# A change to a kernel

A Trainium2 kernel in raw Bass. Each change is traced through the code before it is run; then its result is given, and at the end why.

## The inputs

From the reference program:

~~~python
kernel_name = 'mk_rec_standalone_d1_rec_r8_1d18ba'
~~~

The reference program's inputs, by name, type and shape:

~~~text
r_X: int32 [2048, 39]
L0_rec_emb_table: float32 [39000, 64]
L0_rec_WQ: float32 [3, 64, 64]
L0_rec_WK: float32 [3, 64, 64]
L0_rec_WV: float32 [3, 64, 64]
L0_rec_WR: float32 [3, 64, 64]
L0_rec_W1: float32 [2496, 512]
L0_rec_b1: float32 [512]
L0_rec_W2: float32 [512, 256]
L0_rec_b2: float32 [256]
L0_rec_W3: float32 [256, 1]
L0_rec_b3: float32 [1]
L0_rec_Wlin: float32 [2496, 1]
~~~

## The kernel

This version passes the check below.

~~~python
import itertools
from contextlib import ExitStack
import concourse.bass as bass
from concourse import mybir
F32 = mybir.dt.float32
F32R = mybir.dt.float32r
I32 = mybir.dt.int32
ALU = mybir.AluOpType
ACTF = mybir.ActivationFunctionType
AX = mybir.AxisListType
def autoint(nc, X, table, WQ, WK, WV, WR, W1, b1, W2, b2, W3, b3, Wlin, out):
    BATCH, F = X.shape
    VOCAB = table.shape[0] // F
    D = table.shape[1]
    L = WQ.shape[0]
    H = 2
    DH = D // H
    N1, N2 = W1.shape[1], W2.shape[1]
    TB = 128
    TILES = BATCH // TB
    NP = TB // 2
    UP = 8
    C = UP * F
    UL = NP // UP
    NU = L * UL
    TOTAL = TILES * NU
    XC = NP * F
    FC = (F + 1) // 2
    LASTW = (F - 2 * (FC - 1)) * D
    BK = 4
    NB = FC // BK
    ER = 10
    HF = H * F
    FOLDS = (F - 1).bit_length()
    KR = 64 + F
    W = 512
    KC = N1 // 128
    EAT = W - TB
    G = UP
    SR = 256
    YR = HF + D
    VS = 3
    PS = 2
    XS = 5
    EXP_AT, PV_AT, NEW_AT = 1, 2, 3
    LEAD = 2
    STEPS = TOTAL + NEW_AT + 1
    H1T_AT = FC - 1
    L2_PARTS = [range(0, KC // 2)] + [range(c, c + 1) for c in range(KC // 2, KC)]
    L2_AT = H1T_AT + 1
    CONVERT_AHEAD = 2
    CR = 3
    WS = 4
    L2_LAST = L2_AT + len(L2_PARTS) - 1
    SUM_AT = 0
    W3_AT = 2
    NEXT = 17
    FIELDS_AT = [2, 2, 2, 2, 2, 2, 2, 2, 1, 2, 0, 2, 0, 2, 2, 0, 2, 2, 2, 0, 2, 2, 2, 2]
    FIRST_FIELDS_AT = [10] + 9 * [2] + [1, 2, 1, 2, 2, 1, 2]
    SHUFFLE_AT = {8: 0, 10: 1, 12: 2, 15: 3, 19: 4}
    LAG = NU - NEXT
    GATHERED = list(itertools.accumulate(FIELDS_AT[NEXT:] + FIELDS_AT[:NEXT]))
    FIRST_GATHERED = list(itertools.accumulate(FIRST_FIELDS_AT))
    def chunk_steps(gathered, first, start):
        steps = []
        for n in range(FC):
            ready = first + next(i for i, done in enumerate(gathered) if done >= min(2 * n + 2, F)) + 1
            steps.append(max(ready, steps[-1] + 1 if steps else start))
        return steps
    CHUNK_STEPS = chunk_steps(GATHERED, -LAG, -3)
    FIRST_CHUNK_STEPS = chunk_steps(FIRST_GATHERED, 0, 0)
    def chunk_at(s):
        if s in FIRST_CHUNK_STEPS:
            return 1, FIRST_CHUNK_STEPS.index(s)
        for t in (s // NU + 1, s // NU + 2):
            at = s - (t - 1) * NU
            if 1 < t < TILES and at in CHUNK_STEPS:
                return t, CHUNK_STEPS.index(at)
        return None
    def fields_at(s):
        if s < len(FIRST_GATHERED):
            return 1, range(FIRST_GATHERED[s] - FIRST_FIELDS_AT[s], FIRST_GATHERED[s])
        t, i = (s + LAG) // NU + 1, (s + LAG) % NU
        n = FIELDS_AT[s % NU]
        return (t, range(GATHERED[i] - n, GATHERED[i])) if 1 < t < TILES else (t, range(0))
    ctx = ExitStack()
    with ctx:
        def sb(name, shape, dt=F32):
            return ctx.enter_context(nc.sbuf_tensor(name, shape, dt))
        def bank(name):
            return ctx.enter_context(nc.psum_tensor(name, [128, W], F32))
        def sem(name):
            return ctx.enter_context(nc.semaphore(name))
        ident = sb("ident", [128, 128])
        ones_c = sb("ones_c", [128, 1])
        w_hi = sb("w_hi", [128, L, 3 * 128], F32R)
        w_lo = sb("w_lo", [128, L, 3 * 128], F32R)
        w1_hi = sb("w1_hi", [128, FC, N1], F32R)
        w1_lo = sb("w1_lo", [128, FC, N1], F32R)
        w2 = sb("w2", [128, KC, N2])
        b1_b = sb("b1_b", [128, N1])
        b2_b = sb("b2_b", [128, N2])
        w3_b = sb("w3_b", [128, N2])
        b3_b = sb("b3_b", [128, 1])
        wl_in = sb("wl_in", [F, 2, D])
        wl = sb("wl", [128, F])
        idx_in = sb("idx_in", [128, TILES, F], I32)
        f_off = sb("f_off", [128, F], I32)
        idx_t = sb("idx_t", [128, 2, F], I32)
        emb = sb("emb", [128, ER, 2 * D])
        embT = sb("embT", [128, 2, FC, TB])
        c_hi = sb("c_hi", [128, CR, TB], F32R)
        c_lo = sb("c_lo", [128, CR, TB], F32R)
        xs = sb("xs", [128, 2, XC])
        w1_in = xs[:, 1, 0:WS * N1].rearrange("q (s n) -> q s n", n=N1)
        x_hi = sb("x_hi", [128, XS, C], F32R)
        x_lo = sb("x_lo", [128, XS, C], F32R)
        w_all = embT[:, 1].rearrange("q c b -> q (c b)")[:, 0:L * (3 * 128 + D)].rearrange("q (l c) -> q l c", l=L)
        yv = sb("yv", [128, L, UP, YR])
        v_sb = sb("v_sb", [KR, VS, H, G, DH])
        v_x = sb("v_x", [KR, VS, G, DH])
        mx = sb("mx", [KR, G, H])
        sd = sb("sd", [KR, G, H, F])
        pe_sb = sd
        den = sb("den", [KR, G, H])
        rd = sb("rd", [KR, G, H])
        pn = sb("pn", [KR, PS, G, H, 64])
        pt = sb("pt", [KR, G, 2, F])
        red = sb("red", [128, TILES * NP])
        w_in = red[0:D, 0:2 * L * D].rearrange("q (k d) -> q k d", d=D)
        wT = red[0:D, 2 * L * D:4 * L * D].rearrange("q (k d) -> q k d", d=D)
        h1 = sb("h1", [128, N1])
        h1T = sb("h1T", [128, KC, 128])
        h2 = sb("h2", [128, N2])
        h2w = sb("h2w", [128, N2])
        dnn = sb("dnn", [128, TILES])
        att_o = sb("att_o", [128, TILES])
        dnn_o = sb("dnn_o", [128, TILES])
        tot = sb("tot", [128, TILES])
        y_out = sb("y_out", [TILES, 128])
        X0, X1, Ob, Mb = (bank(n) for n in ("X0", "X1", "Ob", "Mb"))
        XB = [X0, X1]
        SV = ctx.enter_context(nc.psum_tensor("SV", [128, 4 * W], F32))
        sv_regions = SV[0:KR, :].rearrange("q (g w) -> q g w", w=SR)
        sv_scores = sv_regions[:, :, 0:HF].rearrange("q g (h f) -> q g h f", f=F)
        sv_values = sv_regions[:, :, HF:HF + D].rearrange("q g (h c) -> q h g c", c=DH)
        ld_w = sem("ld_w")
        ld_i = sem("ld_i")
        ld_d = sem("ld_d")
        pre_pool = sem("pre_pool")
        pre_dve = sem("pre_dve")
        pre_pe = sem("pre_pe")
        weights_ready = sem("weights_ready")
        ld_w1 = [sem(f"ld_w1_{k}") for k in range(WS)]
        w1_hi_ready = sem("w1_hi_ready")
        w1_lo_ready = sem("w1_lo_ready")
        c_hi_ready = sem("c_hi_ready")
        c_lo_ready = sem("c_lo_ready")
        idx_ready = sem("idx_ready")
        idx_copied = sem("idx_copied")
        gathered = [sem(f"gathered{k}") for k in range(2 * ER)]
        first_tr_ps = sem("first_tr_ps")
        first_embT = sem("first_embT")
        tr_ps = sem("tr_ps")
        embT_ready = sem("embT_ready")
        shuffled = sem("shuffled")
        l1_ps = sem("l1_ps")
        h1_ready = sem("h1_ready")
        h1T_ps = sem("h1T_ps")
        h1T_ready = sem("h1T_ready")
        l2_ps = sem("l2_ps")
        h2_ready = sem("h2_ready")
        h2w_ready = sem("h2w_ready")
        lin_mult = sem("lin_mult")
        lin_sum = sem("lin_sum")
        dchain = sem("dchain")
        xh_ready = sem("xh_ready")
        xl_ready = sem("xl_ready")
        y_ps = sem("y_ps")
        y_ready = sem("y_ready")
        sv_ps = sem("sv_ps")
        v_ready = sem("v_ready")
        v_moved = [sem(f"v_moved{k}") for k in range(VS)]
        mx_ready = sem("mx_ready")
        sd_ready = sem("sd_ready")
        e_ready = sem("e_ready")
        den_ready = sem("den_ready")
        rd_ready = sem("rd_ready")
        pn_ready = sem("pn_ready")
        t_ps = sem("t_ps")
        pt_ready = sem("pt_ready")
        o_ps = sem("o_ps")
        x_new = sem("x_new")
        fin_pe = sem("fin_pe")
        fin_dve = sem("fin_dve")
        fin_act = sem("fin_act")
        stored = sem("stored")
        LD_W = 16 * (2 + 2 * L + 2 * L + 2)
        LD_D = 16 * 5
        block = ctx.enter_context(nc.Block())
        def regions(j):
            return slice(j * (G // 2), (j + 1) * (G // 2))
        def landed(eng, t, f):
            at = f % (2 * ER)
            eng.wait_ge(gathered[at], 16 * (t * len(range(at, F, 2 * ER)) + f // (2 * ER) + 1))
        def chunk_count(t, n):
            return (t - 1) * FC + n + 1
        def layer_of(u):
            return (u % NU) // UL
        def tile_step(s):
            return s // NU, s % NU
        def outputs(u):
            return u // NU * (NU - UL) + min(u % NU + 1, NU - UL)
        def last_outputs(u):
            return u // NU * UL + max(u % NU + 1 - (NU - UL), 0)
        def x_buffer(l):
            return min(l, 1)
        def weighted_outputs(u):
            return xs[:, 1, layer_cols(u)].rearrange("q (p f) -> q p f", f=F)
        def converted_at(s):
            t, n = tile_step(s + CONVERT_AHEAD + 1)
            return (t, n) if n < FC and t < TILES else None
        def chunk_embedded(eng, t, n):
            if t > 0:
                eng.wait_ge(embT_ready, chunk_count(t, n))
            else:
                eng.wait_ge(first_embT, n // BK + 1)
        def layer_cols(u):
            return slice((u % UL) * C, (u % UL + 1) * C)
        def x_pair(u, e, p):
            at = (u % UL) * C + p * F
            return xs[64 * e:64 * e + D, x_buffer(layer_of(u)), at:at + F]
        def at_least(eng, semaphore, value):
            if value > 0:
                eng.wait_ge(semaphore, value)
        @block.sync
        def _(sp):
            sp.dma_start(idx_in[:], X.rearrange("(t p) f -> p t f", p=TB)).then_inc(ld_i, 16)
            sp.dma_start(w_in[:, 0:L, :], WQ.rearrange("l d c -> d l c")).then_inc(ld_w, 16)
            sp.dma_start(w_in[:, L:2 * L, :], WK.rearrange("l d c -> d l c")).then_inc(ld_w, 16)
            sp.wait_ge(pre_pool, 1)
            for l in range(L):
                for e in range(2):
                    lo = 64 * e
                    sp.dma_start(w_all[lo:lo + D, l, 256 + lo:256 + lo + D], WR[l]).then_inc(ld_w, 16)
                    sp.dma_start(w_all[lo:lo + D, l, 384:384 + D], WV[l]).then_inc(ld_w, 16)
            for e in range(2):
                sp.dma_start(wl_in[:, e, :], Wlin.rearrange("(f d) o -> f (d o)", f=F)).then_inc(ld_w, 16)
            sp.dma_start(w2[:], W2.rearrange("(c p) n -> p c n", p=128)).then_inc(ld_d, 16)
            sp.dma_start(b1_b[:], b1[None, :].to_broadcast([128, N1])).then_inc(ld_d, 16)
            sp.dma_start(b2_b[:], b2[None, :].to_broadcast([128, N2])).then_inc(ld_d, 16)
            sp.dma_start(w3_b[:], W3.rearrange("n o -> o n").to_broadcast([128, N2])).then_inc(ld_d, 16)
            sp.dma_start(b3_b[:], b3[None, :].to_broadcast([128, 1])).then_inc(ld_d, 16)
            for n in range(FC):
                w = LASTW if n == FC - 1 else 128
                at_least(sp, w1_lo_ready, n - WS + 1)
                sp.dma_start(w1_in[0:w, n % WS, :], W1[n * 128:n * 128 + w, :]).then_inc(ld_w1[n % WS], 16)
            for u in range(TOTAL):
                sp.wait_ge(v_ready, 2 * (u + 1))
                for b in range(2):
                    lo, hi = 64 * b, 64 * (1 - b)
                    sp.dma_start(v_x[hi:hi + F, u % VS, :, :], v_sb[lo:lo + F, u % VS, 1 - b, :, :]).then_inc(v_moved[u % VS], 16)
            sp.wait_ge(fin_act, 1)
            sp.dma_start(out.rearrange("(t p) o -> t (p o)", p=128), y_out[:]).then_inc(stored, 16)
            sp.wait_ge(stored, 16)
        def shuffle(eng, t, k, e, odd):
            n = BK - 1 if odd and k == NB - 1 else BK
            src = embT[64 * odd:64 * odd + D, t % 2, k * BK:k * BK + n, NP * e:NP * (e + 1)]
            dst = xs[64 * e:64 * e + D, 0, :].rearrange("q (p f) -> q f p", f=F)
            f0 = 2 * BK * k + odd
            return eng.tensor_copy(dst[:, f0:f0 + 2 * (n - 1) + 1:2, :], src)
        @block.gpsimd
        def _(pool):
            nc.gpsimd.memset(w_all, 0.0).then_inc(pre_pool, 1)
            nc.gpsimd.iota(f_off[:], pattern=[[VOCAB, F]], base=0, channel_multiplier=0).then_inc(pre_pool, 1)
            nc.gpsimd.memset(ident[:], 0.0).then_inc(pre_pool, 1)
            pool.wait_ge(pre_pool, 3)
            nc.gpsimd.affine_select(out=ident[:], in_=ident[:], compare_op=ALU.not_equal, fill=1.0, base=0,
                                    pattern=[[-1, 128]], channel_multiplier=1).then_inc(pre_pool, 1)
            nc.gpsimd.memset(pn[:], 0.0).then_inc(pre_pool, 1)
            def gather(t, f):
                n = f // 2
                if f == 0:
                    nc.gpsimd.tensor_copy(idx_t[:, t % 2, :], idx_in[:, t, :]).then_inc(idx_copied, 1)
                    pool.wait_ge(idx_copied, t + 1)
                before = t * FC + n - ER
                if f % 2 == 0 and 0 <= before < FC:
                    pool.wait_ge(first_tr_ps, before // BK + 1)
                elif f % 2 == 0 and before >= FC:
                    pool.wait_ge(tr_ps, before - FC + 1)
                nc.gpsimd.indirect_dma_start(
                    out=emb[:, n % ER, f % 2 * D:(f % 2 + 1) * D], out_offset=None, in_=table,
                    in_offset=bass.IndirectOffsetOnAxis(ap=idx_t[:, t % 2, f:f + 1], axis=0),
                ).then_inc(gathered[f % (2 * ER)], 16)
            def shuffle_for(t, k):
                pool.wait_ge(embT_ready, (t - 1) * FC + BK * (k + 1))
                pool.wait_ge(sv_ps, 2 * ((t - 1) * NU + UL))
                pool.wait_ge(xl_ready, (t - 1) * NU + UL)
                for e in range(2):
                    for odd in range(2):
                        pool.wait_ge(shuffled, t * NB * 4 + k * 4 + e * 2 + odd)
                        shuffle(nc.gpsimd, t, k, e, odd).then_inc(shuffled, 1)
                pool.wait_ge(shuffled, t * NB * 4 + k * 4 + 4)
            pool.wait_ge(idx_ready, 1)
            for f in range(F):
                gather(0, f)
            pool.wait_ge(first_tr_ps, NB)
            for s in range(TOTAL):
                t, ts = tile_step(s)
                at_least(pool, o_ps, s - PV_AT)
                for f in fields_at(s)[1]:
                    gather(fields_at(s)[0], f)
                shuffles = ts in SHUFFLE_AT and t + 1 < TILES
                if shuffles:
                    for back in range(min(4, s + 1)):
                        for f in fields_at(s - back)[1]:
                            landed(pool, fields_at(s - back)[0], f)
                    shuffle_for(t + 1, SHUFFLE_AT[ts])
        @block.tensor
        def _(pe):
            pe.wait_ge(pre_pool, 5)
            pe.wait_ge(ld_w, LD_W)
            for k in range(2 * L):
                nc.tensor.transpose(X0[0:D, k * D:(k + 1) * D], w_in[:, k, :], ident[0:D, 0:D])
            nc.tensor.transpose(X1[0:128, 0:F], wl_in[:].rearrange("f e d -> f (e d)"),
                                ident[0:F, 0:F]).then_inc(pre_pe, 1)
            pe.wait_ge(pre_dve, 1)
            for l in range(L):
                for h in range(H):
                    for e in range(2):
                        last = nc.tensor.matmul([Ob, Mb][h][64 * e:64 * e + D, l * D:(l + 1) * D],
                                                wT[DH * h:DH * (h + 1), L + l, :],
                                                wT[DH * h:DH * (h + 1), l, :], start=True, stop=True)
            last.then_inc(pre_pe, 1)
            pe.wait_ge(weights_ready, 1)
            pe.wait_ge(ld_d, LD_D)
            def first_embedding(k):
                at_least(pe, first_embT, k)
                for c in range(BK):
                    n = k * BK + c
                    w = LASTW if n == FC - 1 else 128
                    for f in range(2 * n, min(2 * n + 2, F)):
                        landed(pe, 0, f)
                    last = nc.tensor.transpose(Mb[0:w, c * 128:(c + 1) * 128], emb[:, n % ER, 0:w], ident[:])
                last.then_inc(first_tr_ps, 1)
            def embedding(t, n, alone):
                w = LASTW if n == FC - 1 else 128
                for f in range(2 * n, min(2 * n + 2, F)):
                    landed(pe, t, f)
                at_least(pe, embT_ready, chunk_count(t, n) - 1)
                nc.tensor.matmul(Ob[0:w, EAT:EAT + TB], emb[:, n % ER, 0:w], ident[:], start=alone, stop=True,
                                 is_transpose=True, skip_group_check=True).then_inc(tr_ps, 1)
            def first_layer(t, n):
                i = t * FC + n
                pe.wait_ge(c_lo_ready, i + 1)
                if n == 0:
                    at_least(pe, h2_ready, t)
                nc.tensor.matmul(Mb[:], c_lo[:, i % CR, :], w1_hi[:, n, :], start=(n == 0), stop=False)
                nc.tensor.matmul(Mb[:], c_hi[:, i % CR, :], w1_lo[:, n, :], start=False, stop=False)
                return nc.tensor.matmul(Mb[:], c_hi[:, i % CR, :], w1_hi[:, n, :], start=False, stop=(n == FC - 1))
            def dense(t, s):
                if s < FC - 1:
                    last = first_layer(t, s + 1)
                    if s == FC - 2:
                        last.then_inc(l1_ps, 1)
                elif s == H1T_AT:
                    pe.wait_ge(h1_ready, t + 1)
                    for c in range(KC):
                        last = nc.tensor.transpose(Mb[:, c * 128:(c + 1) * 128], h1[:, c * 128:(c + 1) * 128], ident[:])
                    last.then_inc(h1T_ps, 1)
                elif s <= L2_LAST:
                    pe.wait_ge(h1T_ready, t + 1)
                    for c in L2_PARTS[s - L2_AT]:
                        last = nc.tensor.matmul(Mb[:, 0:N2], h1T[:, c, :], w2[:, c, :], start=(c == 0), stop=(c == KC - 1))
                    if s == L2_LAST:
                        last.then_inc(l2_ps, 1)
                elif t + 1 < TILES:
                    first_layer(t + 1, 0)
            def product(out_ps, l, at, slot):
                nc.tensor.matmul(out_ps, w_hi[:, l, at:at + 128], x_lo[:, slot, :], start=True, stop=False)
                nc.tensor.matmul(out_ps, w_lo[:, l, at:at + 128], x_hi[:, slot, :], start=False, stop=False)
                return nc.tensor.matmul(out_ps, w_hi[:, l, at:at + 128], x_hi[:, slot, :], start=False, stop=True)
            def transposes(u, j):
                for g in range(G // 2):
                    last = nc.tensor.transpose(XB[j][0:KR, g * 128:g * 128 + KR],
                                               pn[:, u % PS, j * (G // 2) + g, :, :].rearrange("q h f -> q (h f)")[:, 0:KR],
                                               ident[0:KR, 0:KR])
                last.then_inc(t_ps, 1)
            def scores(u):
                l = layer_of(u)
                for j in range(2):
                    at_least(pe, v_ready, 2 * (u - 1) + j + 1)
                    for pp in range(2):
                        for e, b in ((0, 0), (1, 1), (0, 1), (1, 0)):
                            p = 4 * j + 2 * pp + b
                            at = ((2 * j + e) * 2 + pp) * SR
                            last = nc.tensor.matmul(SV[64 * b:64 * b + F, at:at + YR], x_pair(u, e, p),
                                                    yv[64 * e:64 * e + D, l, p, :],
                                                    start=True, stop=True, skip_group_check=True)
                    last.then_inc(sv_ps, 1)
            def attended(u):
                pe.wait_ge(v_moved[u % VS], 32 * (u // VS + 1))
                for p in range(UP):
                    j, pp, b = p // 4, p % 4 // 2, p % 2
                    if p % 4 == 0:
                        pe.wait_ge(pt_ready, 2 * u + j + 1)
                    for e in range(2):
                        g = (2 * j + e) * 2 + pp
                        for h in range(H):
                            lo, po = 64 * h, 64 * e + DH * h
                            v = v_sb[lo:lo + F, u % VS, h, g, :] if b == h else v_x[lo:lo + F, u % VS, g, :]
                            last = nc.tensor.matmul(Ob[po:po + DH, p * F:(p + 1) * F], v, pt[lo:lo + F, g, b, :],
                                                    start=False, stop=True, skip_group_check=True)
                last.then_inc(o_ps, 1)
            for k in range(NB):
                first_embedding(k)
            pe.wait_ge(first_embT, NB)
            pe.wait_ge(w1_lo_ready, FC)
            first_layer(0, 0)
            for s in range(STEPS):
                t, ts = tile_step(s)
                u = s - PV_AT
                if s < TOTAL:
                    pe.wait_ge(xl_ready, s + 1)
                    for h in range(H):
                        at_least(pe, pt_ready, 2 * (u - 1) + h + 1)
                        product(XB[h][:, 0:C], layer_of(s), h * 128, s % XS).then_inc(y_ps, 1)
                    dense(t, ts)
                if 0 < u <= TOTAL:
                    if layer_of(u - 1) == L - 1:
                        pe.wait_ge(lin_mult, last_outputs(u - 1))
                    else:
                        pe.wait_ge(x_new, outputs(u - 1))
                if 0 <= u < TOTAL:
                    if chunk_at(s - 1):
                        pe.wait_ge(embT_ready, chunk_count(*chunk_at(s - 1)))
                    product(Ob[:, 0:C], layer_of(u), 256, u % XS)
                if chunk_at(s):
                    embedding(*chunk_at(s), u < 0)
                if 0 <= u < TOTAL:
                    pe.wait_ge(pn_ready, u + 1)
                    for j in range(2):
                        pe.wait_ge(y_ready, min(2 * s + j + 1, 2 * TOTAL))
                        transposes(u, j)
                if s < TOTAL:
                    pe.wait_ge(y_ready, 2 * s + 2)
                    scores(s)
                if 0 <= u < TOTAL:
                    attended(u)
            pe.wait_ge(lin_sum, TILES * UL)
            for t in range(TILES):
                for e in range(2):
                    lo = 64 * e
                    last = nc.tensor.matmul(X0[lo:lo + NP, t:t + 1], red[lo:lo + D, t * NP:(t + 1) * NP],
                                            ones_c[lo:lo + D, :], start=True, stop=True)
            last.then_inc(fin_pe, 1)
            pe.wait_ge(fin_dve, 2)
            nc.tensor.transpose(X1[0:TILES, 0:128], tot[:], ident[:]).then_inc(fin_pe, 1)
        @block.scalar
        def _(act):
            def first_embedding(k):
                act.wait_ge(first_tr_ps, k + 1)
                n = BK - 1 if k == NB - 1 else BK
                last = nc.scalar.copy(embT[:, 0, k * BK:k * BK + n, :].rearrange("q c b -> q (c b)"), Mb[:, 0:n * 128])
                if n < BK:
                    last = nc.scalar.copy(embT[0:LASTW, 0, k * BK + n, :], Mb[0:LASTW, n * 128:])
                last.then_inc(first_embT, 1)
            def evacuate_embedding(t, n):
                w = LASTW if n == FC - 1 else 128
                act.wait_ge(tr_ps, chunk_count(t, n))
                nc.scalar.copy(embT[0:w, t % 2, n, :], Ob[0:w, EAT:EAT + TB]).then_inc(embT_ready, 1)
            def split_high(u):
                if u % NU < UL:
                    act.wait_ge(shuffled, (u // NU + 1) * NB * 4)
                else:
                    act.wait_ge(x_new, outputs(u - UL))
                at_least(act, o_ps, u - XS + 1)
                nc.scalar.copy(x_hi[:, u % XS, :], xs[:, x_buffer(layer_of(u)), layer_cols(u)]).then_inc(xh_ready, 1)
            def convert_high(t, n):
                i = t * FC + n
                w = LASTW if n == FC - 1 else 128
                chunk_embedded(act, t, n)
                if i >= CR:
                    at_least(act, o_ps, (i - CR) // FC * NU + (i - CR) % FC - PV_AT)
                    act.wait_ge(c_lo_ready, i - CR + 1)
                nc.scalar.copy(c_hi[0:w, i % CR, :], embT[0:w, t % 2, n, :]).then_inc(c_hi_ready, 1)
            act.wait_ge(weights_ready, 1)
            for k in range(NB):
                for n in range(k * BK, (k + 1) * BK):
                    w = LASTW if n == FC - 1 else 128
                    act.wait_ge(ld_w1[n % WS], 16 * (n // WS + 1))
                    nc.scalar.copy(w1_hi[0:w, n, :], w1_in[0:w, n % WS, :]).then_inc(w1_hi_ready, 1)
                first_embedding(k)
                if k == 0:
                    for n in range(CONVERT_AHEAD + 1):
                        convert_high(0, n)
            for u in range(LEAD):
                split_high(u)
            for s in range(STEPS):
                t, ts = tile_step(s)
                u = s - NEW_AT
                if 0 <= u < TOTAL and layer_of(u) < L - 1:
                    act.wait_ge(o_ps, u + 1)
                    if layer_of(u) == 0:
                        at_least(act, lin_sum, (u // NU - 1) * UL + u % UL + 1)
                    nc.scalar.activation(xs[:, 1, layer_cols(u)], Ob[:, 0:C], ACTF.Relu).then_inc(x_new, 1)
                if chunk_at(s - 1):
                    at_least(act, o_ps, s - PV_AT)
                    evacuate_embedding(*chunk_at(s - 1))
                if s + LEAD < TOTAL:
                    split_high(s + LEAD)
                if s < TOTAL:
                    at_least(act, sv_ps, 2 * s)
                    for h in range(H):
                        act.wait_ge(y_ps, 2 * s + h + 1)
                        nc.scalar.copy(yv[:, layer_of(s), :, h * F:(h + 1) * F],
                                       XB[h][:, 0:C].rearrange("q (p f) -> q p f", f=F)).then_inc(y_ready, 1)
                u = s - EXP_AT
                if 0 <= u < TOTAL:
                    at_least(act, pn_ready, u)
                    act.wait_ge(sd_ready, 2 * u + 2)
                    nc.scalar.activation(pe_sb[:], sd[:], ACTF.Exp).then_inc(e_ready, 1)
                    at_least(act, o_ps, u - VS + 1)
                    for j in range(2):
                        nc.scalar.copy(v_sb[:, u % VS, :, regions(j), :], sv_values[:, :, regions(j), :]).then_inc(v_ready, 1)
                if s < TOTAL and ts == H1T_AT:
                    act.wait_ge(h1T_ps, t + 1)
                    nc.scalar.activation(h1T[:].rearrange("q k b -> q (k b)"), Mb[:], ACTF.Relu).then_inc(h1T_ready, 1)
                u = s - PV_AT
                if 0 <= u < TOTAL:
                    at_least(act, o_ps, u)
                    for j in range(2):
                        act.wait_ge(t_ps, 2 * u + j + 1)
                        nc.scalar.copy(pt[:, j * (G // 2):(j + 1) * (G // 2), :, :].rearrange("q g b f -> q (g b) f"),
                                       XB[j][0:KR, :].rearrange("q (n f) -> q n f", f=64)[:, :, 0:F]).then_inc(pt_ready, 1)
                if converted_at(s):
                    convert_high(*converted_at(s))
            act.wait_ge(fin_pe, 2)
            nc.scalar.activation(y_out[:], X1[0:TILES, 0:128], ACTF.Sigmoid).then_inc(fin_act, 1)
        @block.vector
        def _(dve):
            nc.vector.memset(SV[:], 0.0)
            nc.vector.memset(ones_c[:], 1.0)
            nc.vector.memset(w1_hi[LASTW:, FC - 1, :].bitcast(F32), 0.0)
            nc.vector.memset(w1_lo[LASTW:, FC - 1, :].bitcast(F32), 0.0)
            dve.wait_ge(ld_i, 16)
            dve.wait_ge(pre_pool, 2)
            nc.vector.tensor_tensor(idx_in[:], idx_in[:],
                                    f_off[:, None, :].to_broadcast([128, TILES, F]), ALU.add).then_inc(idx_ready, 1)
            dve.wait_ge(pre_pe, 1)
            nc.vector.tensor_copy(wl[:], X1[:, 0:F])
            nc.vector.tensor_copy(red[0:D, 2 * L * D:4 * L * D], X0[0:D, 0:2 * L * D]).then_inc(pre_dve, 1)
            for l in range(L):
                nc.vector.tensor_copy(yv[:, l, :, HF:YR], w_all[:, l:l + 1, 384:384 + D].to_broadcast([128, UP, D]))
            dve.wait_ge(pre_pe, 2)
            for e in range(2):
                lo = 64 * e
                for h in range(H):
                    last = nc.vector.tensor_copy(
                        w_all[lo:lo + D, :, h * 128 + lo:h * 128 + lo + D],
                        [Ob, Mb][h][lo:lo + D, 0:L * D].rearrange("q (l d) -> q l d", l=L))
            last.then_inc(dchain, 1)
            dve.wait_ge(dchain, 1)
            nc.vector.tensor_copy(w_hi[:], w_all[:, :, 0:384]).then_inc(dchain, 1)
            dve.wait_ge(dchain, 2)
            nc.vector.tensor_tensor(w_lo[:], w_all[:, :, 0:384], w_hi[:], ALU.subtract).then_inc(weights_ready, 1)
            dve.wait_ge(ld_d, LD_D)
            def split_low(u):
                dve.wait_ge(xh_ready, u + 1)
                nc.vector.tensor_tensor(x_lo[:, u % XS, :], xs[:, x_buffer(layer_of(u)), layer_cols(u)], x_hi[:, u % XS, :],
                                        ALU.subtract).then_inc(xl_ready, 1)
            def convert_low(t, n):
                i = t * FC + n
                w = LASTW if n == FC - 1 else 128
                dve.wait_ge(c_hi_ready, i + 1)
                nc.vector.tensor_tensor(c_lo[0:w, i % CR, :], embT[0:w, t % 2, n, :], c_hi[0:w, i % CR, :],
                                        ALU.subtract).then_inc(c_lo_ready, 1)
            for k in range(NB):
                for n in range(k * BK, (k + 1) * BK):
                    w = LASTW if n == FC - 1 else 128
                    dve.wait_ge(w1_hi_ready, n + 1)
                    nc.vector.tensor_tensor(w1_lo[0:w, n, :], w1_in[0:w, n % WS, :], w1_hi[0:w, n, :],
                                            ALU.subtract).then_inc(w1_lo_ready, 1)
                dve.wait_ge(first_embT, k + 1)
                if k == 0:
                    for n in range(CONVERT_AHEAD + 1):
                        convert_low(0, n)
                for e in range(2):
                    for odd in range(2):
                        shuffle(nc.vector, 0, k, e, odd).then_inc(shuffled, 1)
            for u in range(LEAD):
                split_low(u)
            def weighted(u):
                dve.wait_ge(o_ps, u + 1)
                if chunk_at(u + PV_AT):
                    dve.wait_ge(embT_ready, chunk_count(*chunk_at(u + PV_AT)))
                nc.vector.scalar_tensor_tensor(out=weighted_outputs(u),
                                               in0=Ob[:, 0:C].rearrange("q (p f) -> q p f", f=F), scalar=0.0,
                                               in1=wl[:, None, :].to_broadcast([128, UP, F]),
                                               op0=ALU.max, op1=ALU.mult).then_inc(lin_mult, 1)
            def summed(u):
                dve.wait_ge(lin_mult, last_outputs(u))
                at = u // NU * NP + u % UL * UP
                nc.vector.tensor_reduce(red[:, at:at + UP], weighted_outputs(u),
                                        AX.X, ALU.add).then_inc(lin_sum, 1)
            def dense_output(t):
                dve.wait_ge(h2_ready, t + 1)
                nc.vector.scalar_tensor_tensor(out=h2w[:], in0=h2[:], scalar=0.0, in1=w3_b[:],
                                               op0=ALU.max, op1=ALU.mult).then_inc(h2w_ready, 1)
                dve.wait_ge(h2w_ready, t + 1)
                nc.vector.tensor_reduce(dnn[:, t:t + 1], h2w[:], AX.X, ALU.add)
            for s in range(TOTAL):
                t, ts = tile_step(s)
                for j in range(2):
                    dve.wait_ge(sv_ps, 2 * s + j + 1)
                    nc.vector.tensor_reduce(mx[:, regions(j), :], sv_scores[:, regions(j)], AX.X, ALU.max).then_inc(mx_ready, 1)
                at_least(dve, e_ready, s)
                for j in range(2):
                    gs = regions(j)
                    dve.wait_ge(mx_ready, 2 * s + j + 1)
                    nc.vector.tensor_tensor(sd[:, gs], sv_scores[:, gs],
                                            mx[:, gs, :, None].to_broadcast([KR, G // 2, H, F]),
                                            ALU.subtract).then_inc(sd_ready, 1)
                u = s - PV_AT
                if u >= 0 and layer_of(u) == L - 1:
                    weighted(u)
                if s + LEAD < TOTAL:
                    split_low(s + LEAD)
                if converted_at(s):
                    convert_low(*converted_at(s))
                if t > 0 and 0 <= ts - SUM_AT < UL:
                    summed(t * NU - UL + ts - SUM_AT)
                if u >= TOTAL - UL:
                    summed(u)
                dve.wait_ge(e_ready, s + 1)
                nc.vector.tensor_reduce(den[:], pe_sb[:], AX.X, ALU.add).then_inc(den_ready, 1)
                dve.wait_ge(den_ready, s + 1)
                nc.vector.reciprocal(rd[:], den[:]).then_inc(rd_ready, 1)
                dve.wait_ge(rd_ready, s + 1)
                at_least(dve, t_ps, 2 * (s - PS + 1))
                nc.vector.tensor_tensor(pn[:, s % PS, :, :, 0:F], pe_sb[:], rd[:, :, :, None].to_broadcast([KR, G, H, F]),
                                        ALU.mult).then_inc(pn_ready, 1)
                if ts == H1T_AT - 2:
                    dve.wait_ge(l1_ps, t + 1)
                    nc.vector.tensor_tensor(h1[:], Mb[:], b1_b[:], ALU.add).then_inc(h1_ready, 1)
                if ts == L2_LAST - 1:
                    dve.wait_ge(l2_ps, t + 1)
                    nc.vector.tensor_tensor(h2[:], Mb[:, 0:N2], b2_b[:], ALU.add).then_inc(h2_ready, 1)
                if ts == W3_AT and t > 0:
                    dense_output(t - 1)
            dense_output(TILES - 1)
            for u in range(TOTAL - PV_AT, TOTAL):
                weighted(u)
                summed(u)
            dve.wait_ge(fin_pe, 1)
            nc.vector.tensor_scalar(att_o[:], X0[:, 0:TILES], 0.0, None, ALU.max)
            nc.vector.tensor_scalar(dnn_o[:], dnn[:], b3_b[:, 0:1], 0.0, ALU.add, ALU.max).then_inc(fin_dve, 1)
            dve.wait_ge(fin_dve, 1)
            nc.vector.tensor_tensor(tot[:], att_o[:], dnn_o[:], ALU.add).then_inc(fin_dve, 1)
_INS = ["r_X", "L0_rec_emb_table", "L0_rec_WQ", "L0_rec_WK", "L0_rec_WV", "L0_rec_WR", "L0_rec_W1", "L0_rec_b1",
        "L0_rec_W2", "L0_rec_b2", "L0_rec_W3", "L0_rec_b3", "L0_rec_Wlin"]
def kernel(**inputs):
    import numpy as np
    import concourse.bacc as bacc
    from concourse.bass_utils import run_bass_kernel_spmd
    nc = bacc.Bacc("TRN2", target_bir_lowering=False, num_devices=1)
    arrays, args = {}, []
    for name in _INS:
        a = np.ascontiguousarray(inputs[name])
        arrays[name] = a
        args.append(nc.dram_tensor(name, a.shape, mybir.dt.from_np(a.dtype), kind="ExternalInput").ap())
    out = nc.dram_tensor("y", (inputs["r_X"].shape[0], 1), F32, kind="ExternalOutput").ap()
    autoint(nc, *args, out)
    r = run_bass_kernel_spmd(nc, [arrays], core_ids=[0])
    return r.results[0]["y"]
~~~

## The check

Each version is built for the chip and then run in the instruction-level simulator with its race detector on. The run must end, and the outputs must be finite and agree with the reference within bounds. A version can fail by a data race, a semaphore race, a deadlock, NaN or inf, wrong values, a read of memory that it has not written, or a refusal by the build. The simulator fills memory that was never written with NaN and refuses most reads of bytes that still belong to an earlier tile.

## Change 1, to the kernel above

~~~diff
--- before.py
+++ after.py
@@ -312,9 +312,6 @@
                     gather(fields_at(s)[0], f)
                 shuffles = ts in SHUFFLE_AT and t + 1 < TILES
                 if shuffles:
-                    for back in range(min(4, s + 1)):
-                        for f in fields_at(s - back)[1]:
-                            landed(pool, fields_at(s - back)[0], f)
                     shuffle_for(t + 1, SHUFFLE_AT[ts])
         @block.tensor
         def _(pe):
~~~

### Trace

1. The diff has one hunk, in the GpSimd stream. It deletes the nested loop calling `landed(pool, fields_at(s - back)[0], f)` ahead of `shuffle_for(t + 1, SHUFFLE_AT[ts])`. Only waits on `gathered[0..19]` go. No increment, operand, shape, bank or index changes. Buffers near them are `emb`, `idx_t`, `embT`, `xs` and the table.

2. Constants. `FIELDS_AT` has 24 entries, so NU=24, L=3, UL=8. `FIRST_FIELDS_AT` sums to 10+18+11=39, so F=39, FC=20, NB=5; ER=10. Shuffles run at ts 8, 10, 12, 15, 19. At s=8 the removed loop covered s=8,7,6,5, two fields each: f 18..25 of tile 1. `landed` only holds the queue until DMAs have arrived.

3. Does the shuffle read bytes that a gather writes? Its source is `embT[..., t % 2, ...]` and its destination `xs[..., 0, :]`. Gathers write `emb` only. The chain emb → Ob → embT passes through PE and ScalarE: PE calls `landed(pe, t, f)` for each field before the transpose, ScalarE waits `tr_ps`, then increments `embT_ready`. The shuffle waits `embT_ready >= (t - 1) * FC + BK * (k + 1)`; for tile 1, k=0 that is 4, and k=4 needs 20. Each value includes the landing of every field concerned. This closes on that wait.

4. Could a new gather overwrite an emb slot early? `gather(1,0)` has before=10, waiting `first_tr_ps >= 3`. `gather(1,20)` has n=10, before=20, so `tr_ps >= 1`. `gather(1,38)` has before=29, so `tr_ps >= 10`. `gather(2,0)` has before=30, so `tr_ps >= 11`. Each is the last transpose of that same slot, since FC is a multiple of ER. The odd field follows its even one on the queue, and that chunk's transpose covered both halves. The old DMA's completion reached PE first, so write after write is ordered too. None of this used the deleted waits.

5. Can two increments of one `gathered` semaphore now be in flight? The Trainium skill warns that two DMAs in flight on one semaphore can fill each other's count. Semaphore 0 takes f=0, f=20, then f=0 of the next tile. Between them stand chunk 0's transpose (`first_tr_ps >= 1`, or `tr_ps`) and chunk 10's. Semaphore 1 takes f=1, 21 and 1, behind the same waits. Semaphore 18 takes 18 and 38, guarded by chunk 9. Semaphore 19 takes only f=19 per tile: `gather(2,18)` waits before=39, `tr_ps >= 20`, while chunk 9 of tile 1 was number 10. PE had met the exact 16-multiple before each next increment is issued, so every count stays unambiguous.

6. Is `idx_t` overwritten while a gather still reads it? `gather(2,0)` copies into slot 0, used by tile 0; the queue has already waited `first_tr_ps >= NB`, which includes all tile 0 landings. `gather(3,0)` reuses slot 1 from tile 1. Before it, `gather(2,38)` waited before=49, `tr_ps >= 30`, so all 20 chunks of tile 1 are done. The copy is visible to gathers through `pool.wait_ge(idx_copied, t + 1)`. Closed on that pair.

7. May the shuffle overwrite `xs` too early now that it may start sooner? Tile 1, k=0 waits `sv_ps >= 16` and `xl_ready >= 8`. The first covers the `x_pair` reads of steps 0..7, and the second covers VectorE's reads and, through `xh_ready`, ScalarE's copies. Tile 2 waits 64 and 32 likewise. Prior shuffles are ordered by the `shuffled` waits of 20, 21, and so on.

8. Is `embT` reuse after the shuffle affected? ScalarE's `split_high` waits `shuffled >= (u // NU + 1) * 20` before the same queue reaches evacuation two tiles later. The deleted lines do not enter that chain.

9. Can progress be lost? Deleting a wait adds no dependency; `shuffled` counts and gather order remain. The port lock between VectorE and GpSimd affects time. Pending descriptors could be a concern, but the prologue already issues f 0..19 with no slot wait, and each later slot is still capped by the transpose waits, so at most 20 fields are outstanding. The skill gives a 16 KiB/partition carveout but no per-gather footprint.

10. Finding: no memory pair or semaphore count depended on the deleted loop. The riskiest access is the earlier shuffle into `xs`, closed by `sv_ps`, `xl_ready` and `embT_ready`; emb reuse is closed by `tr_ps`. The loop looks like pacing of DMAs around Pool copies. The forecast is a pass.

Verdict before the run: it passes the check (chance of passing: 93 in 100).

### Result

The version failed with a data race.

~~~text
RaceCondition: Serialization hazard (Pool instruction with Q7 core 4 reading SBUF partitions 64-79 then Pool instruction with Q7 core 0 reading SBUF partitions 64-79): the earlier instruction completes at semaphore $131 >= 48 and engine Pool has only waited for $131 >= 32 when the current instruction issues; two Q7 cores both reading, or both writing, the same 16 SBUF partitions at the same time can corrupt data and hang the Pool engine (seen on trn2 hardware). Make the Pool engine wait for the earlier instruction's completion before it issues the current one.
Earlier instruction:
I-1462 :  PL DMACopy out=[dt.float32@emb_set+896:[[1280, 128], [1, 64]]] in=[dt.float32@L0_rec_emb_table_set:[[64, 39000], [1, 64]], dt.int32@idx_t_set+53:[[78, 128], [1, 1]], R[Pool_last_index_1460]] queue=qPoolDynamic mode=Copy oob_is_err=True cce_op=AluOpType.bypass single_packet=False ant_dge_precooked=False  update:S[gathered14]+=16
Current instruction:
I-1512 :  PL TensorCopy wait:S[shuffled]>=21 out=[dt.float32@xs_set+1:[[4992, 64], [2, 4], [39, 64]]] in=[dt.float32@embT_set+330240:[[5120, 64], [128, 4], [1, 64]]]  update:S[shuffled]++1
~~~

## Why change 1 failed

Another version passed the same check. Against the failing version:

~~~diff
--- before.py
+++ after.py
@@ -55,9 +55,10 @@
     SUM_AT = 0
     W3_AT = 2
     NEXT = 17
-    FIELDS_AT = [2, 2, 2, 2, 2, 2, 2, 2, 1, 2, 0, 2, 0, 2, 2, 0, 2, 2, 2, 0, 2, 2, 2, 2]
-    FIRST_FIELDS_AT = [10] + 9 * [2] + [1, 2, 1, 2, 2, 1, 2]
+    FIELDS_AT = [2, 2, 2, 2, 3, 2, 2, 2, 0, 2, 0, 2, 0, 2, 2, 0, 2, 2, 2, 0, 2, 2, 2, 2]
+    FIRST_FIELDS_AT = 3 * [4] + 5 * [3] + [0, 2, 0, 2, 2, 0, 2, 2, 2]
     SHUFFLE_AT = {8: 0, 10: 1, 12: 2, 15: 3, 19: 4}
+    FIRST_SHUFFLE_AT = {8: 0, 10: 1, 13: 2, 19: 3, 21: 4}
     LAG = NU - NEXT
     GATHERED = list(itertools.accumulate(FIELDS_AT[NEXT:] + FIELDS_AT[:NEXT]))
     FIRST_GATHERED = list(itertools.accumulate(FIRST_FIELDS_AT))
@@ -307,12 +308,17 @@
             pool.wait_ge(first_tr_ps, NB)
             for s in range(TOTAL):
                 t, ts = tile_step(s)
+                if s <= PV_AT:
+                    at_least(pool, sv_ps, 2 * s)
                 at_least(pool, o_ps, s - PV_AT)
                 for f in fields_at(s)[1]:
                     gather(fields_at(s)[0], f)
-                shuffles = ts in SHUFFLE_AT and t + 1 < TILES
-                if shuffles:
-                    shuffle_for(t + 1, SHUFFLE_AT[ts])
+                shuffle_at = SHUFFLE_AT if t else FIRST_SHUFFLE_AT
+                if ts in shuffle_at and t + 1 < TILES:
+                    for back in range(min(4, s + 1)):
+                        for f in fields_at(s - back)[1]:
+                            landed(pool, fields_at(s - back)[0], f)
+                    shuffle_for(t + 1, shuffle_at[ts])
         @block.tensor
         def _(pe):
             pe.wait_ge(pre_pool, 5)
~~~

The message names gather `(1, 14)`: `idx_t_set+53` is 39 + 14, the increment is on `gathered14`, and its full count is 48 after 16 and 32 from tile 0's f=14 and f=34. It was issued at s=3. At s=8 `shuffle_for(1, 0)` reaches `shuffled>=21`, the copy with e=0, odd=1. Its source `embT[64 * odd:64 * odd + D, ...]` starts at partition 64, so core 0 reads 64-79. The gather reads `idx_t` from partition 0, so core 4 reads 64-79.

At s=8 Pool has waited `o_ps` 6. PE's `embedding` of chunk 6 precedes `attended(5)`, so fields up to 13 are covered; f=14 is the first uncovered one.

The deciding rule, two Q7 cores on the same 16 partitions even when both read, comes from the message. The Trainium skill on the GPSIMD engine adds that consecutive Pool instructions are no barrier between cores.

In the first kernel the deleted loop waited for f 18..25. It never named f=14; likely those later completions cover it. The repair's second hunk restores the loop (f 18..26 at s=8), a real cure by completion waits. The hazard is real on trn2, with possible corruption or a hang.

The trace in hindsight. Step 3 went wrong. It asked only "Does the shuffle read bytes that a gather writes?" and closed on `embT_ready`. It assumed that only overlapping bytes with a write can conflict. Step 2 had reduced the deleted lines to "only holds the queue", and step 6 treated `idx_t` only as something overwritten, never as something a gather reads from partition 0. Step 9 took the question of progress as settled because a deleted wait adds no dependency, but the message names a possible hang of the Pool engine. Step 10's finding that "no memory pair or semaphore count depended on the deleted loop" is false: the reads of `idx_t` and `embT` on partitions 64-79 did. It then dismissed the loop as "pacing of DMAs around Pool copies".

The printed code showed the mismatch: `64 * odd` in the source and `64 * e` in the destination of a Pool `tensor_copy`, against `idx_t[:, t % 2, f:f + 1]` over 128 partitions, with f 14..25 of tile 1, twelve fields, possibly in flight at s=8. The deleted waits were Pool's direct waits on its own gathers just before those copies. Steps 4, 5 and 7 recount correctly for bytes and semaphore counts, but they do not address which core reads which partitions.

To carry over. When waits on earlier Pool work, indirect DMAs included, are removed before a Pool compute instruction whose operand starts at another partition, compare the 16-partition group each Q7 core touches in both, reads against reads too.
